# A change to a kernel

A Trainium2 kernel in raw Bass. Each change is traced through the code before it is run; then its result is given, and at the end why.

## The inputs

The reference program's inputs, by name, type and shape:

~~~text
x: float32 [384, 1024]
src: int32 [6144]
dst: int32 [6144]
edge_type_5: int32 [6144]
L0_gnn_edge_type_weights: float32 [4]
L0_gnn_wq: float32 [1024, 1024]
L0_gnn_bq: float32 [1024]
L0_gnn_wk: float32 [1024, 1024]
L0_gnn_bk: float32 [1024]
L0_gnn_wv: float32 [1024, 1024]
L0_gnn_bv: float32 [1024]
L0_gnn_wiq: float32 [1024, 1024]
L0_gnn_biq: float32 [1024]
L0_gnn_wik: float32 [1024, 1024]
L0_gnn_bik: float32 [1024]
L0_gnn_wiv: float32 [1024, 1024]
L0_gnn_biv: float32 [1024]
L0_gnn_wo: float32 [1024, 1024]
L0_gnn_bo: float32 [1024]
L0_ffn_gate_w: float32 [8, 1024]
L0_ffn_w1: float32 [8, 1024, 704]
L0_ffn_w2: float32 [8, 704, 1024]
L0_ffn_w3: float32 [8, 1024, 704]
~~~

## The kernel

This version passes the check below. Parts that the changes do not touch are left out, as marked.

~~~python
from contextlib import ExitStack
import concourse.bass as bass
from concourse import mybir
P = 128
F32 = mybir.dt.float32
F16 = mybir.dt.float16
BF16 = mybir.dt.bfloat16
I32 = mybir.dt.int32
ALU = mybir.AluOpType
ACT = mybir.ActivationFunctionType
AX = mybir.AxisListType
ds = bass.ds
W_SCALE = 64.0
W_BACK = 1.0 / W_SCALE
ABSENT = 1.0e30
EPS = 1e-5
SLOTS = 6
def gnn_moe_kernel(nc, x_d, src_d, dst_d, etype_d, etw_d, wq, bq, wk, bk, wv, bv, wiq, biq,
                   wik, bik, wiv, biv, wo, bo, gate_w, w1, w2, w3, out_d):
    N, D = x_d.shape
    T = N // P
    KD = D // P
    E = src_d.shape[0]
    NB = E // P
    DH = 64
    NE = 4
# ... lines 27 to 33 left out
    with ExitStack() as ctx:
        def sb(name, shape, dt=F32):
            return ctx.enter_context(nc.sbuf_tensor(name, shape, dt))
# ... lines 37 to 47 stand in the diff
        xn = sb("xn", [P, T, D])
        xt = [sb("xt_hi", [P, KD, N], F16), sb("xt_lo", [P, KD, N], F16)]
        proj = {n: [sb(f"{n}t_hi", [P, KD, N], F16), sb(f"{n}t_lo", [P, KD, N], F16)] for n in "qkv"}
# ... lines 51 to 58 stand in the diff
        bias = sb("bias", [P, 7, KD])
# ... lines 60 to 62 left out
        probs = [sb(f"probs{b}", [P, N]) for b in range(2)]
        pt = [[sb(f"pt_{b}_{h}", [P, T, P], F16) for h in range(2)] for b in range(2)]
        att = [sb(f"att{b}", [P, T, P]) for b in range(2)]
        negmax = sb("negmax", [P, 6])
# ... lines 67 to 73 stand in the diff
        mhalf = sb("mhalf", [P, T])
        ident = sb("ident", [P, P])
# ... lines 76 to 82 left out
        edge = sb("edge", [P, 4, NB])
# ... lines 84 to 89 stand in the diff
        val_i = sb("val_i", [P, NB], I32)
        val = sb("val", [P, NB])
        OH = 4
        oh_src = [sb(f"oh_src{i}", [P, N], BF16) for i in range(OH)]
        oh_dst = [sb(f"oh_dst{i}", [P, N], BF16) for i in range(OH)]
        esum = sb("esum", [P, T, N])
        etyp = sb("etyp", [P, T, N], I32)
        mtmp = sb("mtmp", [P, T, N])
        same = mtmp[:].rearrange("p t n -> p (t n)")
        etw = sb("etw", [P, 4])
        sp_a = sb("sp_a", [P, 4])
        sp_b = sb("sp_b", [P, 4])
        sp_c = sb("sp_c", [P, 4])
        nsoft = sb("nsoft", [P, 4])
# ... lines 104 to 113 left out
        before = sb("before", [P, NE, NE])
        after = sb("after", [P, NE, NE])
# ... lines 116 to 125 left out
        x_in = [sem(f"x_in{t}") for t in range(T)]
        edges_in = sem("edges_in")
        bias_in = sem("bias_in")
        bias_turned = sem("bias_turned")
        bias_ready = sem("bias_ready")
        etw_in = sem("etw_in")
        gate_in = sem("gate_in")
        raw_in = [sem(f"raw_in{i}") for i in range(SLOTS)]
        out_done = sem("out_done")
# ... lines 135 to 140 stand in the diff
        edges_f_ready = sem("edges_f_ready")
# ... lines 142 to 147 left out
        edges_summed = sem("edges_summed")
        mask_step = sem("mask_step")
# ... lines 150 to 158 stand in the diff
        y_split = sem("y_split")
        t3_turned = sem("t3_turned")
        t3_hi = sem("t3_hi")
        t3_split = sem("t3_split")
# ... lines 163 to 167 left out
        att_ready = sem("att_ready")
# ... lines 169 to 187 left out
        block = ctx.enter_context(nc.Block())
# ... lines 189 to 204 stand in the diff
            return f_w1(s) + 1
# ... lines 206 to 215 left out
        inner = [(wiq, "q"), (wik, "k"), (wiv, "v")]
        rows = lambda w: w.rearrange("(r p) i -> r p i", p=P)
        @block.sync
# ... lines 219 to 251 stand in the diff
                                     w[e].rearrange("(k p) c -> p k c", p=P)[:, :, col:col + HALF]
                                     ).then_inc(raw_in[slot], 16)
            for half, row in ((0, HID - HALF), (1, 0)):
                sp.dma_start(raw[5][HALF * half:HALF * (half + 1), :], w2[half, row:row + HALF, :]
                             ).then_inc(raw_in[5], 16)
            def step_loads(i, e, first):
# ... lines 258 to 260 left out
                for j, w in enumerate((w1, w3)):
                    sp.wait_ge(f_lo, f_w1(s - 2) + j + 1)
# ... lines 263 to 269 stand in the diff
                    return
                pe_, pi = (NE - 1, i - 1) if e == 0 else (e - 1, i)
                row = P * pi + (HALF if pe_ % 2 else 0)
                sp.wait_ge(f_lo, f_w2(s - 3) + 1)
# ... lines 274 to 287 left out
        def _(pool):
            steps = [0]
            def link(ins):
                steps[0] += 1
                ins.then_inc(pool_step, 1)
                pool.wait_ge(pool_step, steps[0])
# ... lines 294 to 311 left out
            pool.tensor_copy(iota[:], iota_i[:])
# ... lines 313 to 326 stand in the diff
            ins.then_inc(cwx_ready, 1)
        @block.tensor
        def _(pe):
            def turn3(c, out_bank_, srcs):
                for j in range(3):
# ... lines 332 to 354 stand in the diff
                        mm = pe.matmul(acc, w[wi][:, k, :], act[ai][:, k, :],
                                       start=(k == 0 and wi == 0 and ai == 0),
                                       stop=(k == KD - 1 and wi == 1))
                if last:
                    mm.then_inc(mm_done, 1)
# ... lines 360 to 379 left out
            for j in range(4):
                mm = pe.transpose(bank[7][:, 64 * j:64 * j + NB], edges_f[:, j, :], ident[0:NB, 0:NB])
            mm.then_inc(edges_turned, 1)
# ... lines 383 to 393 stand in the diff
                product(acc_bank[k % 2][:, 0:N], wb[k % 3], xt, range(KD), True)
# ... lines 395 to 398 left out
            per_unit = [3, 3, 3, 3, 2, 2]
# ... lines 400 to 407 stand in the diff
                    for _ in range(per_unit[k]):
# ... lines 409 to 411 left out
            def att_step(r, par, k, scores, tail, first):
                a = 6 * r + (k - 6)
                tp = 1 - par
# ... lines 415 to 422 stand in the diff
                    if k < 2:
# ... lines 424 to 426 left out
                    for n, (qi, ki) in enumerate(((0, 0), (0, 1), (1, 0))):
                        mm = pe.matmul(score_bank[k % 2][:, 0:N], q2[par][qi][lo:hi, P * t:P * (t + 1)],
                                       k2[par][ki][lo:hi, :], start=(n == 0), stop=(n == 2))
                    mm.then_inc(scored, 1)
# ... lines 431 to 438 stand in the diff
                    hh = kk // 3
                    c = turn_count(r, f"P{kk}", first) if k >= 2 else None
                    if k >= 2:
                        pe.wait_ge(t3_split, c + 1)
                    elif k == 1:
# ... lines 444 to 468 stand in the diff
                    pe.wait_ge(y_hi, 2 * r + (U_INNER + (m == 2)) if not (first and m == 0) else U_INNER - 1)
                    acc = acc_bank[(i + m) % 2][:, 0:N]
                    product(acc, wb[m], proj[n], range(0, 3), False)
                    if att_on:
                        att_step(r, 1 - i, 2 * m, True, tail, not tail)
                    product(acc, wb[m], proj[n], range(3, 6), False)
                    if att_on:
                        att_step(r, 1 - i, 2 * m + 1, True, tail, not tail)
                    product(acc, wb[m], proj[n], range(6, KD), True)
# ... lines 478 to 486 left out
                att_step(9, 0, k, False, True, False)
# ... lines 488 to 501 stand in the diff
                if r >= 1:
# ... lines 503 to 505 left out
            for k in range(KD):
                mm = pe.transpose(bank[7][:, NE * k:NE * (k + 1)], gate_n[:, P * k:P * (k + 1)], ident[0:NE, 0:NE])
# ... lines 508 to 514 stand in the diff
                for k in range(KD):
                    for xi, gi in ((0, 0), (0, 1), (1, 0)):
                        mm = pe.matmul(bank[7][:, 64 + NE * t:64 + NE * (t + 1)], xt[xi][:, k, P * t:P * (t + 1)],
# ... lines 518 to 563 left out
        def _(act):
            act.dma_start(edges_i[:, 0, :], src_d.rearrange("(b p) -> b p", p=P)).then_inc(edges_in, 16)
            act.dma_start(edges_i[:, 1, :], dst_d.rearrange("(b p) -> b p", p=P)).then_inc(edges_in, 16)
            act.dma_start(edges_i[:, 2, :], etype_d.rearrange("(b p) -> b p", p=P)).then_inc(edges_in, 16)
# ... lines 568 to 605 stand in the diff
            def att_step(r, par, k, scores, tail, first):
                a = 6 * r + (k - 6)
                tp = 1 - par
# ... lines 609 to 622 stand in the diff
                    act.activation(probs[k % 2][:], masked[k % 2][:], ACT.Exp, scale=-1.0,
                                   bias=negmax[:, k:k + 1], accum_out=rowsum[:, k:k + 1]).then_inc(prob_ready, 1)
# ... lines 625 to 635 stand in the diff
                    if m == 0:
                        y_part(it, k6, 3, biasq[:, ds(r, 1)], q2[i][0][:], None, -0.125 * W_BACK)
                    elif m == 1:
                        y_part(it, k6, 4, bias[:, 4, ds(r, 1)], k2[i][0][:], None, W_BACK)
# ... lines 640 to 643 left out
            with act.Fori(5, 8) as it:
                for i in range(2):
                    inner_phase(2 * it + (i - 8), it, i, True, True)
            for k in range(6):
# ... lines 648 to 656 stand in the diff
                    act.wait_ge(*wait)
                act.activation(wb[b][0][:].rearrange("p k c -> p (k c)"), raw[slot][:], ACT.Copy,
                               scale=W_SCALE).then_inc(f_hi, 1)
            f_part(0, w1_landed(0, 0, 0), 0, (mm_done, U_ALL - 1))
            f_part(1, w1_landed(0, 0, 1), 1, (mm_done, U_ALL))
# ... lines 662 to 669 stand in the diff
                b = par
# ... lines 671 to 693 left out
        def _(dve):
            counts = {}
            def link(ins, s):
# ... lines 697 to 730 stand in the diff
            link(dve.tensor_scalar(edges_f[:, 3, :], edges_i[:, 2, :], 0.0, 4.0, ALU.is_equal, ALU.mult), mask_step)
            link(dve.scalar_tensor_tensor(out=edges_f[:, 2, :], in0=edges_i[:, 2, :], scalar=-1.0,
                                          in1=edges_f[:, 3, :], op0=ALU.add, op1=ALU.add), mask_step)
            dve.scalar_tensor_tensor(out=edges_f[:, 3, :], in0=edges_i[:, 0, :], scalar=float(N),
                                     in1=edges_i[:, 1, :], op0=ALU.mult, op1=ALU.add).then_inc(edges_f_ready, 1)
            dve.wait_ge(etw_in, 16)
            link(dve.tensor_scalar(sp_c[:], etw[:], -1.0, None, ALU.mult), mask_step)
            dve.tensor_tensor(sp_a[:], etw[:], sp_c[:], ALU.max).then_inc(soft_a, 1)
            dve.wait_ge(edges_turned, 1)
# ... lines 740 to 752 stand in the diff
                    dve.wait_ge(mm_done, 6 * it + (k + 1))
                else:
                    dve.wait_ge(y_hi, hi_count)
                dve.tensor_scalar(y, acc_bank[k % 2][:, 0:N], scale, b, ALU.mult, ALU.add).then_inc(y_ready, 1)
# ... lines 757 to 760 left out
            def compare_keys(n):
# ... lines 762 to 764 left out
                for j in range(4):
                    b = 4 * n + j
                    ins = dve.scalar_tensor_tensor(out=same[:, P * (4 * (n % 2) + j):P * (4 * (n % 2) + j + 1)], in0=score_bank[n % 2][:, P * j:P * (j + 1)],
                                                   scalar=edge[:, 3, b:b + 1], in1=upper[:], op0=ALU.is_equal,
# ... lines 769 to 775 stand in the diff
                y_part(0, k, bias[:, n, i:i + 1], ybuf[k % 2][:], W_BACK, k + 1)
# ... lines 777 to 782 left out
            def one_hots(it, n):
# ... lines 784 to 789 left out
                dve.tensor_scalar(oh_dst[n % OH][:], iota[:], edge[:, 1, ds(b, 1)], val[:, ds(b, 1)],
                                  ALU.is_equal, ALU.mult).then_inc(oh_ready, 1)
            per_unit = [3, 3, 3, 3, 2, 2]
# ... lines 793 to 799 stand in the diff
                            dve.tensor_scalar(oh_src[n % OH][:], iota[:], edge[:, 0, b:b + 1], None, ALU.is_equal)
                            dve.tensor_scalar(oh_dst[n % OH][:], iota[:], edge[:, 1, b:b + 1], val[:, b:b + 1],
                                              ALU.is_equal, ALU.mult).then_inc(oh_ready, 1)
                        else:
                            one_hots(it, n)
                        n += 1
                    m, i = k // 2, k % 2
                    y_part(it, k, bias[:, m, ds(2 * it + i, 1)], ybuf[k % 2][:], W_BACK, 6 * it + (k + 1))
                    y_lo(6 * it + (k + 1), 6 * it + (k + 1), ybuf[k % 2][:], proj["qkv"[m]][0][:, 2 * it + i, :],
                         proj["qkv"[m]][1][:, 2 * it + i, :])
# ... lines 810 to 839 stand in the diff
                if (k == 0 and tail) or (k > 0 and scores):
                    kk = (k - 1) % 6
                    dve.wait_ge(prob_ready, a)
                    dve.reciprocal(rinv[:, kk:kk + 1], rowsum[:, kk:kk + 1]).then_inc(inv_ready, 1)
                if scores:
                    dve.tensor_tensor_reduce(out=masked[k % 2][:], in0=score_bank[k % 2][:, 0:N],
                                             in1=negmask[:, k % 3, :], scale=1.0, scalar=3.0e38, op0=ALU.add,
                                             op1=ALU.min, accum_out=negmax[:, k:k + 1]).then_inc(masked_max, 1)
# ... lines 848 to 868 stand in the diff
                    u1 = 6 * it + (k6 + 1)
                    if m == 0:
                        y_part(it, k6, biasq[:, ds(r, 1)], ybuf[0][:], -0.125 * W_BACK, 2 * r + (U_INNER + 1))
                        y_lo(u1, 2 * r + (U_INNER + 1), ybuf[0][:], q2[i][0][:], q2[i][1][:])
                    elif m == 1:
                        y_part(it, k6, bias[:, 4, ds(r, 1)], ybuf[1][:], W_BACK, 2 * r + (U_INNER + 2))
# ... lines 875 to 882 stand in the diff
                    inner_phase(2 * it + (i - 8), it, i, True, True)
# ... lines 884 to 887 left out
            def residual(r):
# ... lines 889 to 900 stand in the diff
            def f_part(f1, slot, b):
                dve.wait_ge(f_hi, f1)
                dve.scalar_tensor_tensor(out=wb[b][1][:].rearrange("p k c -> p (k c)"), in0=raw[slot][:],
# ... lines 904 to 920 stand in the diff
            link(dve.tensor_scalar(lg[:], logits, W_BACK, None, ALU.mult), route_step)
# ... lines 922 to 1001 left out
~~~

## The check

Each version is built for the chip and then run in the instruction-level simulator with its race detector on. The run must end, and the outputs must be finite and agree with the reference within bounds. A version can fail by a data race, a semaphore race, a deadlock, NaN or inf, wrong values, a read of memory that it has not written, or a refusal by the build. The simulator fills memory that was never written with NaN and refuses most reads of bytes that still belong to an earlier tile. The race detector takes semaphore waits and drains, with what follows from them, as order. Queue order serves between TensorE's matmuls and transposes, except in the row-tile case below; on another engine it does not order a compute instruction's write after an earlier compute instruction's read, whatever the distance. It also counts as data races, when nothing orders them, two engines on one PSUM bank and 32-partition quadrant, reads included; two matmuls from different row tiles of one tiling mode into one bank and quadrant; and two Pool instructions in which different Q7 cores both read or both write the same 16 partitions, the cores being counted from each operand's start partition. A wait on an engine's compute instruction covers its earlier compute instructions. Most reads of SBUF or PSUM bytes last written under another tensor's name are refused, padding included.

## Change 1, to the kernel above

~~~diff
--- before.py
+++ after.py
@@ -37,11 +37,11 @@
         def sem(name):
             return ctx.enter_context(nc.semaphore(name))
         bank = [ctx.enter_context(nc.psum_tensor(f"bank{i}", [P, 512], F32)) for i in range(8)]
-        turn_bank = bank[0:2]
         acc_bank = bank[2:4]
         score_bank = bank[4:6]
-        t3_bank = bank[6]
-        pv_bank = bank[7]
+        t3_bank = [bank[6], bank[0]]
+        pv_bank = [bank[7], bank[1]]
+        ln_bank = [bank[4], bank[5], bank[6], bank[0]]
         edge_bank = [bank[4], bank[5], bank[7]]
         out_bank = bank[2:8]
         x = sb("x", [P, T, D])
@@ -51,8 +51,8 @@
         q2 = [[sb(f"q2_{b}_{h}", [P, N], F16) for h in range(2)] for b in range(2)]
         k2 = [[sb(f"k2_{b}_{h}", [P, N], F16) for h in range(2)] for b in range(2)]
         v2 = [[sb(f"v2_{b}_{h}", [P, T, P], F16) for h in range(2)] for b in range(2)]
-        ot = [sb("ot_hi", [P, KD, N], F16), sb("ot_lo", [P, KD, N], F16)]
         raw = [sb(f"raw{i}", [P, D]) for i in range(SLOTS)]
+        wn = [[sb(f"wn{b}_{h}", [P, D], F16) for h in range(2)] for b in range(2)]
         wb = [[sb(f"w{b}_{h}", [P, KD, P], F16) for h in range(2)] for b in range(3)]
         ybuf = [sb(f"y{b}", [P, N]) for b in range(2)]
         yv = sb("yv", [P, N])
@@ -67,7 +67,7 @@
         rowsum = sb("rowsum", [P, 6])
         rinv = sb("rinv", [P, 6])
         negmask = sb("negmask", [P, T, N])
-        stats = sb("stats", [P, T, 2, 6])
+        stats = sb("stats", [P, T, KD, 6])
         mv = sb("mv", [P, T, 2])
         veps = sb("veps", [P, T])
         rstd = sb("rstd", [P, T])
@@ -84,6 +84,8 @@
         batch_i = sb("batch_i", [P, NB], I32)
         batch_e = sb("batch_e", [P, NB])
         keyb = sb("keyb", [P, NB, P])
+        ot_room = keyb[:].rearrange("p b c -> p (b c)").bitcast(F16)
+        ot = [ot_room[:, KD * N * h:KD * N * (h + 1)].rearrange("p (k n) -> p k n", k=KD) for h in range(2)]
         later = sb("later", [P, NB])
         keep = sb("keep", [P, NB])
         expo = sb("expo", [P, NB])
@@ -135,6 +137,7 @@
         consts = sem("consts")
         pool_step = sem("pool_step")
         norm_step = sem("norm_step")
+        norm2_step = sem("norm2_step")
         rstd_made = sem("rstd_made")
         xn_ready = sem("xn_ready")
         edge_step = sem("edge_step")
@@ -150,9 +153,9 @@
         mask_ready = sem("mask_ready")
         soft_a = sem("soft_a")
         soft_b = sem("soft_b")
-        w_turned = sem("w_turned")
         w_hi = sem("w_hi")
         w_lo = sem("w_lo")
+        w_in = [sem(f"w_in{b}") for b in range(3)]
         mm_done = sem("mm_done")
         y_ready = sem("y_ready")
         y_hi = sem("y_hi")
@@ -189,16 +192,23 @@
         U_INNER = 3 * KD
         U_OUT = 6 * KD
         U_ALL = 7 * KD
-        C_LN = KD
+        C_LN = 2 * T
         def c_base(r):
             return C_LN + 6 + 8 * (r - 2)
         C_OUT = c_base(9) + 2
         C_LN2 = C_OUT + KD
         def turn_count(r, what, first):
             if first:
-                return C_LN + ["V", "P0", "P1", "P2", "P3", "P4"].index(what)
-            order = ["P5", "O"] if isinstance(r, int) and r == 9 else ["V", "P5", "P0", "P1", "P2", "O", "P3", "P4"]
-            return c_base(r) + order.index(what)
+                return C_LN + turn_order(True).index(what)
+            return c_base(r) + turn_order(False, r).index(what)
+        def turn_order(first, r=None):
+            if first:
+                return ["V", "P0", "P1", "P2", "P3", "P4"]
+            if isinstance(r, int) and r == 9:
+                return ["P5", "O"]
+            return ["V", "P5", "P0", "P1", "P2", "O", "P3", "P4"]
+        def turn_parity(what, first, r=None):
+            return turn_order(first, r).index(what) % 2
         def f_w1(s):
             return 3 * s - 1 if not (isinstance(s, int) and s == 0) else 0
         def f_w3(s):
@@ -219,33 +229,38 @@
         def _(sp):
             for t in range(T):
                 sp.dma_start(x[:, t, :], x_d[P * t:P * (t + 1), :]).then_inc(x_in[t], 16)
-            for j, w in enumerate((wq, wk, wv)):
-                for i in range(2):
-                    sp.dma_start(raw[2 * j + i][:], rows(w)[i]).then_inc(raw_in[2 * j + i], 16)
-            with sp.Fori(1, 4) as it:
-                for j, w in enumerate((wq, wk, wv)):
-                    for i in range(2):
-                        s = 2 * j + i
-                        sp.wait_ge(w_turned, 12 * it + 2 * s - 10)
-                        sp.dma_start(raw[s][:], rows(w)[2 * it + i]).then_inc(raw_in[s], 16)
-            with sp.Fori(4, 8) as it:
-                for i in range(2):
-                    for j, (w, _) in enumerate(inner):
-                        s = 3 * i + j
-                        sp.wait_ge(w_turned, 12 * it + 2 * s - 10)
-                        sp.dma_start(raw[s][:], rows(w)[2 * it + (i - 8)]).then_inc(raw_in[s], 16)
-            for r in range(KD):
-                u = U_OUT + r
-                sp.wait_ge(w_turned, 2 * u - 10)
-                sp.dma_start(raw[u % SLOTS][:], rows(wo)[r]).then_inc(raw_in[u % SLOTS], 16)
+            outer = [(w, i) for w in (wq, wk, wv) for i in range(2)]
+            inner_w = [(w, i) for i in range(2) for w, _ in inner]
+            for k, (w, i) in enumerate(outer):
+                sp.dma_start(raw[k][:], rows(w)[i]).then_inc(raw_in[k], 16)
+            def turn_w(it, k):
+                for part, made in ((0, w_hi), (1, w_lo)):
+                    sp.wait_ge(made, 6 * it + (k + 1))
+                    if part == 0 and not (isinstance(it, int) and 6 * it + k < 3):
+                        sp.wait_ge(mm_done, 6 * it + (k - 2))
+                    sp.dma_start_transpose(out=wb[k % 3][part][:], in_=wn[k % 2][part][:]
+                                           ).then_inc(w_in[k % 3], 16)
+            def round_(it, blocks, base):
+                for k, (w, i) in enumerate(blocks):
+                    turn_w(it, k)
+                    sp.dma_start(raw[k][:], rows(w)[base + i]).then_inc(raw_in[k], 16)
+            round_(0, outer, 2)
+            with sp.Fori(1, 3) as it:
+                round_(it, outer, 2 * it + 2)
+            round_(3, inner_w, 0)
+            with sp.Fori(4, 7) as it:
+                round_(it, inner_w, 2 * it - 6)
+            round_(7, [(wo, i) for i in range(6)], 0)
+            for k in range(KD):
+                turn_w(8 + k // 6, k % 6)
+                if k < 2:
+                    sp.dma_start(raw[k][:], rows(wo)[6 + k]).then_inc(raw_in[k], 16)
             def load13(slot, w, e, col):
                 dst = raw[slot][:].rearrange("p (k c) -> p k c", k=KD)
                 sp.dma_start(dst, w[e].rearrange("(k p) c -> p k c", p=P)[:, :, ds(col, P)]
                              ).then_inc(raw_in[slot], 16)
             for s in range(2):
                 for w, slot in ((w1, w1_slot[s]), (w3, w1_slot[s] + 1)):
-                    prev = {0: U_ALL - 2, 1: U_ALL - 1, 3: U_ALL - 5, 4: U_ALL - 4}[slot]
-                    sp.wait_ge(w_turned, 2 * prev + 2)
                     dst = raw[slot][:].rearrange("p (k c) -> p k c", k=KD)
                     for half, e, col in ((0, 2 * s, HID - HALF), (1, 2 * s + 1, 0)):
                         sp.dma_start(dst[:, :, HALF * half:HALF * (half + 1)],
@@ -263,7 +278,6 @@
                     load13(w1_slot[par] + j, w, e, col)
                 slot = w2_slot[1 - par]
                 if first and e == 0:
-                    sp.wait_ge(w_turned, 2 * (U_ALL - 6) + 2)
                     for half, row in ((0, HID - HALF), (1, 0)):
                         sp.dma_start(raw[slot][HALF * half:HALF * (half + 1), :],
                                      w2[2 + half, row:row + HALF, :]).then_inc(raw_in[slot], 16)
@@ -313,14 +327,17 @@
             pool.tensor_copy(batch_e[:], batch_i[:])
             link(pool.tensor_scalar(diag_w[:], ident[:], 2.0 ** (30 - 127), None, ALU.mult))
             pool.memset(negmax[:], 0.0).then_inc(consts, 1)
+            for t in range(T):
+                pool.wait_ge(norm_step, 4 * t + 4)
+                pool.tensor_tensor(rstd[:, t:t + 1], veps[:, t:t + 1], mhalf[:, t:t + 1], ALU.pow).then_inc(rstd_made, 1)
             pool.wait_ge(edge_step, 2)
             pool.tensor_copy(keyb[:, 0:24, :], edge[:, 3, 0:24].unsqueeze(2).to_broadcast([P, 24, P])
                              ).then_inc(keyb_ready, 1)
             pool.tensor_copy(keyb[:, 24:NB, :], edge[:, 3, 24:NB].unsqueeze(2).to_broadcast([P, 24, P])
                              ).then_inc(keyb_ready, 1)
-            for n in range(2):
-                pool.wait_ge(norm_step, (n + 1) * 10)
-                pool.tensor_tensor(rstd[:], veps[:], mhalf[:], ALU.pow).then_inc(rstd_made, 1)
+            for t in range(T):
+                pool.wait_ge(norm2_step, KD * T + 2 * (t + 1))
+                pool.tensor_tensor(rstd[:, t:t + 1], veps[:, t:t + 1], mhalf[:, t:t + 1], ALU.pow).then_inc(rstd_made, 1)
             pool.wait_ge(route_step, 11)
             for e in range(NE):
                 ins = pool.tensor_copy(cwx[e], cw[:, :, e].unsqueeze(2).to_broadcast([P, T, P]))
@@ -332,23 +349,17 @@
                     mm = pe.transpose(out_bank_[:, P * j:P * (j + 1)], srcs(j), ident[:])
                 mm.then_inc(t3_turned, 1)
             def layer_norm_turns(c0):
-                for t in range(T):
-                    pe.wait_ge(xn_ready, T * (1 if c0 else 0) + t + 1)
-                for k in range(KD):
-                    c = c0 + k
-                    if c >= 3:
-                        pe.wait_ge(t3_split, c - 2)
-                    turn3(c, bank[4 + k % 3], lambda j: xn[:, j, P * k:P * (k + 1)])
-            def turn_w(it, k, first=False):
-                pe.wait_ge(raw_in[k], 16 * (it + 1))
-                for half in range(2):
-                    if not first:
-                        pe.wait_ge(w_lo, 12 * it + (2 * k - 1 + half))
+                for c in range(2 * T):
+                    t, half = c // 2, c % 2
+                    pe.wait_ge(xn_ready, (T if c0 else 0) + t + 1)
+                    if c0 + c >= 4:
+                        pe.wait_ge(t3_split, c0 + c - 3)
                     for j in range(4):
-                        kk = 4 * half + j
-                        mm = pe.transpose(turn_bank[half][:, P * j:P * (j + 1)],
-                                          raw[k][:, P * kk:P * (kk + 1)], ident[:])
-                    mm.then_inc(w_turned, 1)
+                        k = 4 * half + j
+                        mm = pe.transpose(ln_bank[c % 4][:, P * j:P * (j + 1)], xn[:, t, P * k:P * (k + 1)], ident[:])
+                    mm.then_inc(t3_turned, 1)
+            def w_ready(it, k):
+                pe.wait_ge(w_in[k % 3], 64 * it + 32 * (k // 3 + 1))
             def product(acc, w, act, ks, last):
                 for k in ks:
                     for wi, ai in ((0, 0), (0, 1), (1, 0)):
@@ -383,11 +394,9 @@
             pe.wait_ge(bias_in, 16 * 7)
             pe.transpose(bank[3][:, 0:7 * KD], bias_rows[:], ident[0:7 * KD, 0:7 * KD]).then_inc(bias_turned, 1)
             layer_norm_turns(0)
-            turn_w(0, 0, first=True)
-            pe.wait_ge(t3_split, KD)
+            pe.wait_ge(t3_split, C_LN)
             for k in range(6):
-                turn_w(0 if k < 5 else 1, (k + 1) % 6)
-                pe.wait_ge(w_lo, 2 * k + 2)
+                w_ready(0, k)
                 if k >= 2:
                     pe.wait_ge(y_hi, k - 1)
                     pe.wait_ge(y_ready, k - 1)
@@ -400,8 +409,7 @@
             with pe.Fori(1, 4) as it:
                 n = 0
                 for k in range(6):
-                    turn_w(it if k < 5 else it + 1, (k + 1) % 6)
-                    pe.wait_ge(w_lo, 12 * it + (2 * k + 2))
+                    w_ready(it, k)
                     pe.wait_ge(y_hi, 6 * it + (k - 1))
                     pe.wait_ge(y_ready, 6 * it + (k - 1))
                     product(acc_bank[k % 2][:, 0:N], wb[k % 3], xt, range(KD), True)
@@ -415,8 +423,8 @@
                 if k == 0 and scores:
                     c = turn_count(r, "V", first)
                     pe.wait_ge(y_ready, 3 * r + U_INNER)
-                    pe.wait_ge(t3_split, c)
-                    turn3(c, t3_bank, lambda j: yv[:, P * j:P * (j + 1)])
+                    pe.wait_ge(t3_split, c - 1)
+                    turn3(c, t3_bank[turn_parity("V", first)], lambda j: yv[:, P * j:P * (j + 1)])
                 if scores:
                     hh, t = k // 3, k % 3
                     lo, hi = DH * hh, DH * (hh + 1)
@@ -431,8 +439,8 @@
                 if (k == 0 and tail) or (k > 0 and scores):
                     c = turn_count(r, f"P{(k - 1) % 6}", first)
                     pe.wait_ge(prob_ready, a)
-                    pe.wait_ge(t3_split, c)
-                    turn3(c, t3_bank, lambda j: probs[(k - 1) % 2][:, P * j:P * (j + 1)])
+                    pe.wait_ge(t3_split, c - 1)
+                    turn3(c, t3_bank[turn_parity(f"P{(k - 1) % 6}", first, r)], lambda j: probs[(k - 1) % 2][:, P * j:P * (j + 1)])
                 if (k < 2 and tail) or (k >= 2 and scores):
                     kk = (k - 2) % 6
                     vb = v2[tp if k < 2 else par]
@@ -444,25 +452,24 @@
                         pe.wait_ge(t3_split, turn_count(r, "P5", False) + 1)
                     else:
                         pe.wait_ge(t3_split, c_base(r))
-                    if not (first and k == 2):
-                        pe.wait_ge(att_ready, a - 2)
+                    if not (first and k < 4):
+                        pe.wait_ge(att_ready, a - 3)
                     n = 0
                     for j in range(T):
                         for pi, vi in ((0, 0), (0, 1), (1, 0)):
-                            mm = pe.matmul(pv_bank[:, 0:DH], pt[k % 2][pi][:, j, :],
+                            mm = pe.matmul(pv_bank[k % 2][:, 0:DH], pt[k % 2][pi][:, j, :],
                                            vb[vi][:, j, DH * hh:DH * (hh + 1)], start=(n == 0), stop=(n == 8))
                             n += 1
                     mm.then_inc(pv_done, 1)
                 if k == 3 and tail:
                     c = turn_count(r, "O", False)
                     pe.wait_ge(att_ready, 6 * r - 6)
-                    pe.wait_ge(t3_split, c)
-                    turn3(c, t3_bank, lambda j: att[tp][:, j, :])
+                    pe.wait_ge(t3_split, c - 1)
+                    turn3(c, t3_bank[turn_parity("O", False, r)], lambda j: att[tp][:, j, :])
             def inner_phase(r, it, i, first, att_on, tail):
                 for m, n in enumerate("qkv"):
                     k6 = 3 * i + m
-                    turn_w(it if k6 < 5 else it + 1, (k6 + 1) % 6)
-                    pe.wait_ge(w_lo, 12 * it + (2 * k6 + 2))
+                    w_ready(it, k6)
                     if first:
                         pe.wait_ge(y_split, U_INNER - 4 + 2 * m)
                     pe.wait_ge(y_ready, 6 * it + (k6 - 1))
@@ -488,14 +495,12 @@
             def out_turn(r):
                 c = C_OUT + r
                 pe.wait_ge(y_ready, U_OUT + r + 1)
-                pe.wait_ge(t3_split, c)
-                turn3(c, t3_bank, lambda j: ybuf[r % 2][:, P * j:P * (j + 1)])
+                pe.wait_ge(t3_split, c - 1)
+                turn3(c, t3_bank[r % 2], lambda j: ybuf[r % 2][:, P * j:P * (j + 1)])
             pe.wait_ge(t3_split, C_OUT)
             for r in range(KD):
                 u = U_OUT + r
-                if r < KD - 1:
-                    turn_w((u + 1) // 6, (u + 1) % 6)
-                pe.wait_ge(w_lo, 2 * u + 2)
+                w_ready(u // 6, u % 6)
                 pe.wait_ge(y_ready, u - 1)
                 acc = acc_bank[u % 2][:, 0:N]
                 product(acc, wb[u % 3], ot, range(4), False)
@@ -508,7 +513,7 @@
             mm.then_inc(gate_turned, 1)
             out_turn(KD - 1)
             layer_norm_turns(C_LN2)
-            pe.wait_ge(t3_split, C_LN2 + KD)
+            pe.wait_ge(t3_split, C_LN2 + C_LN)
             pe.wait_ge(gate_split, 1)
             for t in range(T):
                 n = 0
@@ -568,38 +573,38 @@
             act.dma_start(etw[:], etw_d.partition_broadcast(P)).then_inc(etw_in, 16)
             for n, b in enumerate((bq, bk, bv, biq, bik, biv, bo)):
                 act.dma_start(bias_rows[KD * n:KD * (n + 1), :], b.rearrange("(r p) -> r p", p=P)).then_inc(bias_in, 16)
-            def split_turn(c, hi_count, src, dst):
-                act.wait_ge(t3_turned, c + 1)
-                act.activation(dst, src[:, 0:N], ACT.Copy).then_inc(t3_hi, 1)
-            def w_halves(it, k, b, wait_mm):
-                for half in range(2):
-                    if half == 0 and wait_mm is not None:
-                        act.wait_ge(mm_done, wait_mm)
-                    act.wait_ge(w_turned, 12 * it + (2 * k + half + 1))
-                    act.activation(wb[b][0][:, 4 * half:4 * half + 4, :],
-                                   turn_bank[half][:].rearrange("p (k c) -> p k c", k=4), ACT.Copy,
-                                   scale=W_SCALE).then_inc(w_hi, 1)
+            def layer_norm_hi(c0):
+                for c in range(2 * T):
+                    t, half = c // 2, c % 2
+                    act.wait_ge(t3_turned, c0 + c + 1)
+                    act.activation(xt[0][:, 4 * half:4 * half + 4, P * t:P * (t + 1)],
+                                   ln_bank[c % 4][:].rearrange("p (k c) -> p k c", k=4), ACT.Copy).then_inc(t3_hi, 1)
+            def w_part(it, k):
+                act.wait_ge(raw_in[k], 16 * (it + 1))
+                if not (isinstance(it, int) and 6 * it + k < 2):
+                    p, j = (it, k - 2) if k >= 2 else (it - 1, k + 4)
+                    act.wait_ge(w_in[j % 3], 64 * p + 32 * (j // 3 + 1))
+                act.activation(wn[k % 2][0][:], raw[k][:], ACT.Copy, scale=W_SCALE).then_inc(w_hi, 1)
+            def w_ahead(it, k):
+                w_part(it if k < 4 else it + 1, (k + 2) % 6)
             act.wait_ge(soft_a, 1)
             act.activation(sp_b[:], sp_a[:], ACT.Exp, scale=-1.0).then_inc(soft_b, 1)
             act.wait_ge(soft_b, 1)
             act.activation(sp_c[:], sp_b[:], ACT.Ln, bias=1.0).then_inc(soft_b, 1)
-            for k in range(KD):
-                split_turn(k, k, bank[4 + k % 3], xt[0][:, k, :])
-            w_halves(0, 0, 0, None)
+            w_part(0, 0)
+            layer_norm_hi(0)
+            w_part(0, 1)
             def y_part(it, k, n, b, dst, count, scale):
                 act.wait_ge(mm_done, 6 * it + (k + 1))
                 act.activation(dst, acc_bank[k % 2][:, 0:N], ACT.Identity, bias=b, scale=scale).then_inc(y_hi, 1)
             act.wait_ge(bias_ready, 1)
             for k in range(6):
-                if k < 5:
-                    w_halves(0, k + 1, (k + 1) % 3, k - 1 if k >= 2 else None)
-                else:
-                    w_halves(1, 0, 0, k - 1)
+                w_ahead(0, k)
                 n, i = k // 2, k % 2
                 y_part(0, k, n, bias[:, n, i:i + 1], proj["qkv"[n]][0][:, i, :], k + 1, W_BACK)
             with act.Fori(1, 4) as it:
                 for k in range(6):
-                    w_halves(it if k < 5 else it + 1, (k + 1) % 6, (k + 1) % 3, 6 * it + (k - 1))
+                    w_ahead(it, k)
                     n, i = k // 2, k % 2
                     y_part(it, k, n, bias[:, n, ds(2 * it + i, 1)], proj["qkv"[n]][0][:, 2 * it + i, :],
                            6 * it + (k + 1), W_BACK)
@@ -609,14 +614,14 @@
                 if k == 0 and scores:
                     c = turn_count(r, "V", first)
                     act.wait_ge(t3_turned, c + 1)
-                    act.activation(v2[par][0][:].rearrange("p t c -> p (t c)"), t3_bank[:, 0:N],
+                    act.activation(v2[par][0][:].rearrange("p t c -> p (t c)"), t3_bank[turn_parity("V", first)][:, 0:N],
                                    ACT.Copy).then_inc(t3_hi, 1)
                 if (k == 0 and tail) or (k > 0 and scores):
                     c = turn_count(r, f"P{(k - 1) % 6}", first)
                     if not (first and k < 3):
                         act.wait_ge(pv_done, a - 2)
                     act.wait_ge(t3_turned, c + 1)
-                    act.activation(pt[k % 2 ^ 1][0][:].rearrange("p t c -> p (t c)"), t3_bank[:, 0:N],
+                    act.activation(pt[k % 2 ^ 1][0][:].rearrange("p t c -> p (t c)"), t3_bank[turn_parity(f"P{(k - 1) % 6}", first, r)][:, 0:N],
                                    ACT.Copy).then_inc(t3_hi, 1)
                 if scores:
                     act.wait_ge(masked_max, a + 1)
@@ -625,11 +630,11 @@
                 if k == 3 and tail:
                     c = turn_count(r, "O", False)
                     act.wait_ge(t3_turned, c + 1)
-                    act.activation(ot[0][:, r - 2, :], t3_bank[:, 0:N], ACT.Copy).then_inc(t3_hi, 1)
+                    act.activation(ot[0][:, r - 2, :], t3_bank[turn_parity("O", False, r)][:, 0:N], ACT.Copy).then_inc(t3_hi, 1)
             def inner_phase(r, it, i, att_on, tail):
                 for m in range(3):
                     k6 = 3 * i + m
-                    w_halves(it if k6 < 5 else it + 1, (k6 + 1) % 6, (m + 1) % 3, 6 * it + (k6 - 1))
+                    w_ahead(it, k6)
                     if att_on:
                         att_step(r, 1 - i, 2 * m, True, tail, not tail)
                         att_step(r, 1 - i, 2 * m + 1, True, tail, not tail)
@@ -648,9 +653,8 @@
                 att_step(8, 1, k, True, True, False)
             for k in range(4):
                 att_step(9, 0, k, False, True, False)
-            for r in range(KD - 1):
-                u = U_OUT + r + 1
-                w_halves(u // 6, u % 6, u % 3, u - 2)
+            for r in range(2, KD):
+                w_part((U_OUT + r) // 6, (U_OUT + r) % 6)
             def f_part(slot, landed, b, wait):
                 act.wait_ge(raw_in[slot], landed)
                 if wait is not None:
@@ -662,8 +666,7 @@
             act.wait_ge(gate_turned, 1)
             act.activation(gt[0][:].rearrange("p k e -> p (k e)"), bank[7][:, 0:NE * KD], ACT.Copy,
                            scale=W_SCALE).then_inc(gate_hi, 1)
-            for k in range(KD):
-                split_turn(C_LN2 + k, 0, bank[4 + k % 3], xt[0][:, k, :])
+            layer_norm_hi(C_LN2)
             act.wait_ge(route_step, 3)
             act.activation(pr[:], lg[:], ACT.Exp).then_inc(route_exp, 1)
             def step(s, s_half, par, nxt):
@@ -697,34 +700,35 @@
                 counts[s] = counts.get(s, 0) + 1
                 ins.then_inc(s, 1)
                 dve.wait_ge(s, counts[s])
-            def layer_norm(n, wait_x):
-                for t in range(T):
-                    if wait_x:
-                        dve.wait_ge(x_in[t], 16)
-                    for h in range(2):
-                        counts[norm_step] = counts.get(norm_step, 0) + 1
-                        dve.bn_stats(stats[:, t, h, :], x[:, t, 512 * h:512 * (h + 1)]).then_inc(norm_step, 1)
-                dve.wait_ge(norm_step, 10 * n + 6)
-                for t in range(T):
-                    dve.bn_aggr(mv[:, t, :], stats[:, t].rearrange("p h s -> p (h s)")).then_inc(norm_step, 1)
-                dve.wait_ge(norm_step, 10 * n + 9)
-                dve.tensor_scalar(veps[:], mv[:, :, 1], EPS, None, ALU.add).then_inc(norm_step, 1)
-                counts[norm_step] = 10 * (n + 1)
-                dve.wait_ge(rstd_made, n + 1)
-                for t in range(T):
-                    dve.tensor_scalar(xn[:, t, :], x[:, t, :], mv[:, t, 0:1], rstd[:, t:t + 1],
-                                      ALU.subtract, ALU.mult).then_inc(xn_ready, 1)
+            def var_of(t, n, chunks, step, base):
+                dve.bn_aggr(mv[:, t, :], stats[:, t, 0:chunks].rearrange("p h s -> p (h s)")).then_inc(step, 1)
+                dve.wait_ge(step, base + 1)
+                dve.tensor_scalar(veps[:, t:t + 1], mv[:, t, 1:2], EPS, None, ALU.add).then_inc(step, 1)
+            def norm1_stats(t):
+                dve.wait_ge(x_in[t], 16)
+                for h in range(2):
+                    dve.bn_stats(stats[:, t, h, :], x[:, t, 512 * h:512 * (h + 1)]).then_inc(norm_step, 1)
+                dve.wait_ge(norm_step, 4 * t + 2)
+                var_of(t, 1, 2, norm_step, 4 * t + 2)
+            def normed(n, t):
+                dve.wait_ge(rstd_made, T * (n - 1) + t + 1)
+                dve.tensor_scalar(xn[:, t, :], x[:, t, :], mv[:, t, 0:1], rstd[:, t:t + 1],
+                                  ALU.subtract, ALU.mult).then_inc(xn_ready, 1)
+            def layer_norm_lo(c0, hi0):
+                for c in range(2 * T):
+                    t, half = c // 2, c % 2
+                    part = (slice(None), slice(4 * half, 4 * half + 4), slice(P * t, P * (t + 1)))
+                    lo_of_turn(c0 + c, hi0 + c + 1, ln_bank[c % 4][:].rearrange("p (k c) -> p k c", k=4),
+                               xt[0][part], xt[1][part])
             def lo_of_turn(c, hi_count, src, hi_part, lo_part):
                 dve.wait_ge(t3_hi, hi_count)
                 dve.tensor_tensor(lo_part, src, hi_part, ALU.subtract).then_inc(t3_split, 1)
-            def w_halves(it, k, b):
-                for half in range(2):
-                    dve.wait_ge(w_hi, 12 * it + (2 * k + half + 1))
-                    part = slice(4 * half, 4 * half + 4)
-                    dve.scalar_tensor_tensor(out=wb[b][1][:, part, :],
-                                             in0=turn_bank[half][:].rearrange("p (k c) -> p k c", k=4),
-                                             scalar=W_SCALE, in1=wb[b][0][:, part, :],
-                                             op0=ALU.mult, op1=ALU.subtract).then_inc(w_lo, 1)
+            def w_part(it, k):
+                dve.wait_ge(w_hi, 6 * it + (k + 1))
+                dve.scalar_tensor_tensor(out=wn[k % 2][1][:], in0=raw[k][:], scalar=W_SCALE, in1=wn[k % 2][0][:],
+                                         op0=ALU.mult, op1=ALU.subtract).then_inc(w_lo, 1)
+            def w_ahead(it, k):
+                w_part(it if k < 4 else it + 1, (k + 2) % 6)
             dve.wait_ge(edges_in, 48)
             dve.tensor_copy(edges_f[:, 0, :], edges_i[:, 0, :])
             dve.tensor_copy(edges_f[:, 1, :], edges_i[:, 1, :])
@@ -740,13 +744,18 @@
             dve.tensor_copy(edge[:, 3, :], bank[7][:, 192:192 + NB]).then_inc(edge_step, 1)
             dve.tensor_copy(edge[:, 0:3, :], bank[7][:, 0:192].rearrange("p (j b) -> p j b", j=3)[:, :, 0:NB]
                             ).then_inc(edge_step, 1)
+            norm1_stats(0)
+            norm1_stats(1)
+            normed(1, 0)
+            norm1_stats(2)
+            normed(1, 1)
+            w_part(0, 0)
+            normed(1, 2)
+            layer_norm_lo(0, 0)
+            w_part(0, 1)
             dve.wait_ge(bias_turned, 1)
             dve.tensor_copy(bias[:].rearrange("p n r -> p (n r)"), bank[3][:, 0:7 * KD]).then_inc(bias_ready, 1)
             dve.wait_ge(bias_ready, 1)
-            layer_norm(0, True)
-            for k in range(KD):
-                lo_of_turn(k, k + 1, bank[4 + k % 3][:, 0:N], xt[0][:, k, :], xt[1][:, k, :])
-            w_halves(0, 0, 0)
             link(dve.tensor_scalar(biasq[:], bias[:, 3, :], -0.125, None, ALU.mult), mask_step)
             def y_part(it, k, b, y, scale, hi_count=None):
                 if hi_count is None:
@@ -769,7 +778,7 @@
                                                    op1=ALU.mult, accum_out=later[:, b:b + 1])
                 ins.then_inc(keys_compared, 1)
             for k in range(6):
-                w_halves(0 if k < 5 else 1, (k + 1) % 6, (k + 1) % 3)
+                w_ahead(0, k)
                 compare_keys(2 * k)
                 compare_keys(2 * k + 1)
                 n, i = k // 2, k % 2
@@ -793,7 +802,7 @@
             def round_(it, static):
                 n = 0
                 for k in range(6):
-                    w_halves(it if k < 5 else it + 1, (k + 1) % 6, (k + 1) % 3)
+                    w_ahead(it, k)
                     for _ in range(per_unit[k]):
                         if static and n < OH:
                             b = n
@@ -810,30 +819,30 @@
             round_(1, True)
             with dve.Fori(2, 4) as it:
                 round_(it, False)
-            def read_edge_sums():
-                dve.wait_ge(edges_summed, 1)
-                for t in range(T):
-                    ins = dve.tensor_copy(esum[:, t, :], edge_bank[t][:, 0:N])
-                link(ins, mask_step)
-                dve.wait_ge(soft_b, 2)
-                link(dve.scalar_tensor_tensor(out=nsoft[:], in0=etw[:], scalar=0.0, in1=sp_c[:],
-                                              op0=ALU.max, op1=ALU.add), mask_step)
-                link(dve.tensor_scalar(nsoft[:], nsoft[:], -1.0, None, ALU.mult), mask_step)
-                flat = lambda a: a[:].rearrange("p t n -> p (t n)")
-                link(dve.tensor_scalar(flat(etyp), flat(esum).bitcast(I32), 23, 3,
-                                       ALU.logical_shift_right, ALU.bitwise_and), mask_step)
-                link(dve.tensor_scalar(flat(negmask), flat(esum), 0.0, ABSENT, ALU.is_le, ALU.mult), mask_step)
+            def mask_tile(t):
+                if t == 0:
+                    dve.wait_ge(edges_summed, 1)
+                    dve.wait_ge(soft_b, 2)
+                    link(dve.scalar_tensor_tensor(out=nsoft[:], in0=etw[:], scalar=0.0, in1=sp_c[:],
+                                                  op0=ALU.max, op1=ALU.add), mask_step)
+                    link(dve.tensor_scalar(nsoft[:], nsoft[:], -1.0, None, ALU.mult), mask_step)
+                nm, es, et = negmask[:, t, :], esum[:, t, :], etyp[:, t, :]
+                link(dve.tensor_copy(es, edge_bank[t][:, 0:N]), mask_step)
+                link(dve.tensor_scalar(et, es.bitcast(I32), 23, 3, ALU.logical_shift_right, ALU.bitwise_and),
+                     mask_step)
+                link(dve.tensor_scalar(nm, es, 0.0, ABSENT, ALU.is_le, ALU.mult), mask_step)
                 for k in range(4):
-                    link(dve.tensor_scalar(flat(mtmp), flat(etyp), float(k), nsoft[:, k:k + 1],
+                    link(dve.tensor_scalar(mtmp[:, k % T, :], et, float(k), nsoft[:, k:k + 1],
                                            ALU.is_equal, ALU.mult), mask_step)
-                    link(dve.tensor_tensor(flat(negmask), flat(negmask), flat(mtmp), ALU.add), mask_step)
-                dve.tensor_scalar(negmax[:], negmax[:], 1.0, None, ALU.mult).then_inc(mask_ready, 1)
+                    link(dve.tensor_tensor(nm, nm, mtmp[:, k % T, :], ALU.add), mask_step)
+                if t == T - 1:
+                    dve.tensor_scalar(negmax[:], negmax[:], 1.0, None, ALU.mult).then_inc(mask_ready, 1)
             def att_step(r, par, k, scores, tail, first):
                 a = 6 * r + (k - 6)
                 tp = 1 - par
                 if k == 0 and scores:
                     c = turn_count(r, "V", first)
-                    lo_of_turn(c, c + 1, t3_bank[:, 0:N], v2[par][0][:].rearrange("p t c -> p (t c)"),
+                    lo_of_turn(c, c + 1, t3_bank[turn_parity("V", first)][:, 0:N], v2[par][0][:].rearrange("p t c -> p (t c)"),
                                v2[par][1][:].rearrange("p t c -> p (t c)"))
                 if scores:
                     dve.wait_ge(scored, a + 1)
@@ -848,21 +857,23 @@
                 if (k == 0 and tail) or (k > 0 and scores):
                     c = turn_count(r, f"P{(k - 1) % 6}", first)
                     b = k % 2 ^ 1
-                    lo_of_turn(c, c + 1, t3_bank[:, 0:N], pt[b][0][:].rearrange("p t c -> p (t c)"),
+                    lo_of_turn(c, c + 1, t3_bank[turn_parity(f"P{(k - 1) % 6}", first, r)][:, 0:N], pt[b][0][:].rearrange("p t c -> p (t c)"),
                                pt[b][1][:].rearrange("p t c -> p (t c)"))
                 if (k < 2 and tail) or (k >= 2 and scores):
                     kk = (k - 2) % 6
                     dve.wait_ge(pv_done, a - 1)
                     dve.wait_ge(inv_ready, a - 1)
                     dve.tensor_scalar(att[tp if k < 2 else par][:, kk % 3, DH * (kk // 3):DH * (kk // 3 + 1)],
-                                      pv_bank[:, 0:DH], rinv[:, kk:kk + 1], None, ALU.mult).then_inc(att_ready, 1)
+                                      pv_bank[k % 2][:, 0:DH], rinv[:, kk:kk + 1], None, ALU.mult).then_inc(att_ready, 1)
                 if k == 3 and tail:
                     c = turn_count(r, "O", False)
-                    lo_of_turn(c, c + 1, t3_bank[:, 0:N], ot[0][:, r - 2, :], ot[1][:, r - 2, :])
-            def inner_phase(r, it, i, att_on, tail):
+                    lo_of_turn(c, c + 1, t3_bank[turn_parity("O", False, r)][:, 0:N], ot[0][:, r - 2, :], ot[1][:, r - 2, :])
+            def inner_phase(r, it, i, att_on, tail, decode=False):
                 for m in range(3):
                     k6 = 3 * i + m
-                    w_halves(it if k6 < 5 else it + 1, (k6 + 1) % 6, (m + 1) % 3)
+                    w_ahead(it, k6)
+                    if decode:
+                        mask_tile(m)
                     if att_on:
                         att_step(r, 1 - i, 2 * m, True, tail, not tail)
                         att_step(r, 1 - i, 2 * m + 1, True, tail, not tail)
@@ -875,8 +886,7 @@
                         y_lo(u1, 2 * r + (U_INNER + 2), ybuf[1][:], k2[i][0][:], k2[i][1][:])
                     else:
                         y_part(it, k6, bias[:, 5, ds(r, 1)], yv[:], W_BACK)
-            inner_phase(0, 4, 0, False, False)
-            read_edge_sums()
+            inner_phase(0, 4, 0, False, False, decode=True)
             inner_phase(1, 4, 1, True, False)
             with dve.Fori(5, 8) as it:
                 for i in range(2):
@@ -889,12 +899,15 @@
                 c = C_OUT + r
                 dve.wait_ge(t3_turned, c + 1)
                 part = x[:, :, P * r:P * (r + 1)]
-                dve.tensor_tensor(part, t3_bank[:, 0:N].rearrange("p (t c) -> p t c", t=T), part,
+                dve.tensor_tensor(part, t3_bank[r % 2][:, 0:N].rearrange("p (t c) -> p t c", t=T), part,
                                   ALU.add).then_inc(t3_split, 1)
+                dve.wait_ge(t3_split, c + 1)
+                for t in range(T):
+                    dve.bn_stats(stats[:, t, r, :], x[:, t, P * r:P * (r + 1)]).then_inc(norm2_step, 1)
             for r in range(KD):
                 u = U_OUT + r
-                if r < KD - 1:
-                    w_halves((u + 1) // 6, (u + 1) % 6, (u + 1) % 3)
+                if r < KD - 2:
+                    w_part((u + 2) // 6, (u + 2) % 6)
                 if r >= 1:
                     residual(r - 1)
                 y_part(u // 6, u % 6, bias[:, 6, r:r + 1], ybuf[r % 2][:], W_BACK)
@@ -904,17 +917,18 @@
                                          scalar=W_SCALE, in1=wb[b][0][:].rearrange("p k c -> p (k c)"),
                                          op0=ALU.mult, op1=ALU.subtract).then_inc(f_lo, 1)
             residual(KD - 1)
-            dve.wait_ge(t3_split, C_LN2)
-            f_part(1, 0, 0)
-            f_part(2, 1, 1)
+            dve.wait_ge(norm2_step, KD * T)
+            for t in range(T):
+                var_of(t, 2, KD, norm2_step, KD * T + 2 * t)
+            for t in range(T):
+                normed(2, t)
             dve.wait_ge(gate_hi, 1)
             dve.scalar_tensor_tensor(out=gt[1][:].rearrange("p k e -> p (k e)"), in0=bank[7][:, 0:NE * KD],
                                      scalar=W_SCALE, in1=gt[0][:].rearrange("p k e -> p (k e)"),
                                      op0=ALU.mult, op1=ALU.subtract).then_inc(gate_split, 1)
-            layer_norm(1, False)
-            for k in range(KD):
-                c = C_LN2 + k
-                lo_of_turn(c, c + 1 - KD, bank[4 + k % 3][:, 0:N], xt[0][:, k, :], xt[1][:, k, :])
+            f_part(1, 0, 0)
+            layer_norm_lo(C_LN2, C_LN2 - KD)
+            f_part(2, 1, 1)
             dve.wait_ge(logits_done, 1)
             logits = bank[7][:, 64:64 + T * NE].rearrange("p (t e) -> p t e", e=NE)
             spread = lambda a: a.unsqueeze(2).to_broadcast([P, T, NE])
~~~

### Trace

1. The diff, hunk by hunk.
   - Banks: `t3_bank` becomes banks 6 and 0, `pv_bank` 7 and 1, `ln_bank` 4, 5, 6, 0; `turn_bank` goes.
   - SBUF: `wn` is added, `stats` becomes [P, T, KD, 6], `ot` becomes an F16 view of `keyb`.
   - Semaphores: `norm2_step` and `w_in[3]` come, `w_turned` goes; `C_LN` is 2*T, and `turn_order`/`turn_parity` appear.
   - SP: `turn_w` makes DMA transposes `wn` -> `wb`; `round_` reloads `raw`; two `w_turned` waits go.
   - Pool: per-tile `rstd`, the first three ahead of `keyb`.
   - PE: `layer_norm_turns` makes six turns of four blocks; `w_ready` replaces `turn_w`; waits become `c - 1` and `a - 3`.
   - ACT: `w_part`, `w_ahead` and `layer_norm_hi`; parity-chosen banks.
   - DVE: per-tile norm, `w_part`, the bias copy moved below the norm, `mask_tile`, and `bn_stats` in `residual`.

2. Weight path, first trips. Block u=0: ACT writes `wn[0][0]` and raises `w_hi` to 1; DVE writes `wn[0][1]`, `w_lo` 1. SP's transposes wait on these and give `w_in[0]` 16+16. PE's `64 * it + 32 * (k // 3 + 1)` is 32 for u=0 and 64 for u=3; round 1 starts at 96. The two DMAs share a semaphore, yet only their full sum is awaited. All transposes go out from SP, so there is one stream.

3. Does `wb` get overwritten while in use? Block u waits for `mm_done` at u-2, so product u-3 is over. Does `wn` get overwritten? ACT's `w_part(1, 0)` has k=0, hence j=4, and waits `w_in[1]` at 64, the full count of block 4. DVE's low half follows `w_hi`. Both close.

4. Loads. After `turn_w(it, k)` SP has waited on both readers of `raw[k]`. Rounds 0, 1, 2 load rows 2, 4, 6 upwards; round 3 loads inner rows 0 and 1; rounds 4 to 6 load from 2, 4, 6; round 7 loads `wo` 0 to 5, then 6 and 7 follow. `raw[0]` has 1+8+1=10 loads, and `w_part(9, 0)` waits 160. The removed `w_turned` waits are covered because SP has already passed `w_lo` at 56. No cycle shows: block u+2's cast needs only `w_in` of block u, which needs product u-3.

5. First norm. For t=0 `norm_step` goes 1, 2 (stats), 3 (aggregate), 4 (`veps`); Pool waits 4, then 8 and 12. `normed` waits `rstd_made` at 1, 2, 3. PE turns c=0..5 use banks 4, 5, 6, 0, 4, 5; c=4 waits `t3_split` 1 and c=5 waits 2. These close.

6. The moved bias copy. PE writes the biases with `pe.transpose(bank[3][:, 0:7 * KD], ...)`. DVE formerly read bank 3 before its whole first norm, so the first `t3_split` came after the read. Now the order on DVE is `layer_norm_lo(0, 0)`, `w_part(0, 1)`, and only then `dve.tensor_copy(bias..., bank[3][:, 0:7 * KD])`. Who next writes bank 3? `acc_bank = bank[2:4]`, so product k=1 writes `acc_bank[1]`, which is bank 3, on all quadrants.

7. Is product 1 held behind that copy? PE's waits are `t3_split` at 6, raised by `layer_norm_lo`, before the copy; then `w_ready(0, 0)`; product 0 into bank 2; then `w_ready(0, 1)`, `w_in[1]` at 32. That comes from SP's low transpose, which waits `w_lo` at 2, raised by DVE's `w_part(0, 1)`, the instruction just ahead of the copy. The waits on `y_hi` and `y_ready` stand under `if k >= 2`. ACT waits `bias_ready` only after its own `w_part(0, 1)`, so `w_hi` at 2 carries nothing either. Product 2 would be covered through `w_part(0, 2)`, but product 1 is not.

8. Could the left-out lines after product 0 supply the edge? They are not printed. The key blocks 0 and 1 need `keyb`, which Pool makes after `edge_step` 2, ahead of the copy; DVE's `compare_keys(0)` comes after the copy, but nothing printed makes PE wait for it before product 1. On the printed lines, a TensorE write and a VectorE read of bank 3 stand unordered. The Trainium skill's PSUM page counts engines on one bank and quadrant at once as a collision, and here the bytes overlap too. The DMA delay makes it benign in time, though time is not order.

9. Attention banks. Turn order is V, P0..P4 first (parities 0,1,0,1,0,1), then eight per r, then P5, O at r=9: strict alternation. With `t3_split` at c-1, turn c-2 of the same bank has been read. PV index a-2 reuses the bank of a-4, drained at `att_ready` a-3. Bank 7's edge sums are read in `mask_tile(2)`, before the third inner `y_ready`, which V awaits at 3+24=27. These hold.

10. `mask_tile` links every instruction, and `mtmp` slots 0, 1, 2, 0 are reused after waits. `ot` uses 12288 of `keyb`'s 24576 bytes under one tensor's name, written first at r=2, long after the keys were compared.

11. Second norm. `residual` waits `t3_split` c+1 before `bn_stats`; `norm2_step` reaches 24, then 26, 28, 30, which Pool's waits match. The second turns wait up to C_LN2, so banks 6 and 0 are free of the out turns. SBUF shrinks: `wn` costs 8 KiB and `ot` returns 12 KiB.

12. Weighing: one fault, steps 6 to 8, present on every schedule because no semaphore carries it. The 3-D output of the DMA transpose is the remaining build risk, with nothing printed against it. The forecast is a data race on bank 3 between the bias copy and product 1.

Verdict before the run: it fails with a data race (chance of passing: 13 in 100).

### Result

The version failed with a data race.

~~~text
PsumBankConflict: PSUM bank conflict (core 0): PE WRITE(bank3) and the earlier DVE READ(bank3) both use PSUM bank 3, partitions 0-31, and nothing orders them: the earlier instruction is DVE instruction #33 and engine PE is only synchronized with DVE instructions through #32.
Prior Instruction I-3823 : DVE TensorCopy wait:S[bias_turned]>=1 out=[dt.float32@bias_set:[[56, 128], [1, 56]]] in=[dt.float32@bank3_set:[[512, 128], [1, 56]]]  update:S[bias_ready]++1
Current Instruction I-637 :  PE Matmult wait:S[w_in1]>=32 out=[dt.float32@bank3_set:[[512, 128], [1, 384]]] in=[dt.float16@xt_hi_set:[[3072, 128], [1, 384]], dt.float16@w1_0_set:[[1024, 128], [1, 128]]] start_tensor_calc=True stop_tensor_calc=False tile_size=(128, 128) tile_position=(0, 0) 
~~~

## Trying a fix

Steps 6 to 8 of the trace found this fault. DVE #33 is the bias copy that raises `bias_ready`; #32 is `w_part(0, 1)`, all that PE's `w_in1` >= 32 reaches. PE needs a wait on `bias_ready` before product 1; placed there, it keeps the change's DVE order.

~~~diff
--- before.py
+++ after.py
@@ -398,4 +398,6 @@
             for k in range(6):
                 w_ready(0, k)
+                if k == 1:
+                    pe.wait_ge(bias_ready, 1)
                 if k >= 2:
                     pe.wait_ge(y_hi, k - 1)
~~~

The new wait orders product 1, and every later write of bank 3, after the DVE copy. It adds no cycle: the copy needs `bias_turned`, raised earlier by PE, and the norm and `w_part(0, 1)` ahead of it need no product. `bias_ready` has one increment and its other waits keep their count. The main risk is a later fault that the stop at product 1 hid, such as where the left-out lines raise `edges_summed` against `mask_tile(0)`. Chance of passing: 80 in 100.

The patched version passed the check.

The pass confirms that the wait closes the race and that no later fault was hidden behind it; the forecast's risk at `edges_summed` did not appear. The patched version was not run on a chip. The patch cures the fault and adds one wait. It gives up only product 1's freedom to start before the bias copy. The cause's "PE needs a wait on `bias_ready`" is too narrow: moving the copy ahead of `w_part(0, 1)` would also supply the order, though no run tested that.

## Why change 1 failed

The deciding rule is in the check, and the Trainium skill's PSUM page agrees: a TensorE write and a VectorE read in one bank and quadrant must be ordered, and hardware does not arbitrate. A wait covers an engine's instructions only up to the one that raised the awaited count.

In the passing kernel the copy preceded the whole first norm, so PE's `t3_split` wait covered it.

The hazard is real on a chip, but one DMA transpose, that of the low half, lies between DVE's `w_part(0, 1)` and the matmul (the high half's waits only for `w_hi`), so an actual overlap is unlikely; not run.

The trace in hindsight. The forecast was right, and by the real cause: step 7 decided it, tracing product 1's `w_in[1]` back to `w_lo` 2, one instruction short of the copy.

Step 1, "two `w_turned` waits go", counts only those ahead of the expert loads; the diff removes five such waits on SP.

Step 4, "needs only `w_in` of block u", is false: `w_part` also waits `raw_in[k]` at `16 * (it + 1)`. No cycle follows, since that load is issued earlier on SP.

Step 10, "links every instruction", is false: the closing `dve.tensor_scalar(negmax[:], ...)` only raises `mask_ready`.

Step 8 left open what the left-out lines after product 0 do; the message settles that they gave no order before product 1. Step 12's build doubt over the transpose output is settled too: the failing version was built and reached the simulator, and the patched version passed with that operand form.

To carry over. When a PSUM read is moved later on its engine, find the next access to that bank and quadrant by another engine, and check that its waits reach the moved instruction itself, and not merely the one ahead of it.
